# A change to a kernel

A Trainium2 kernel in raw Bass. Each change is traced through the code before it is run; then its result is given, and at the end why.

## The kernel

This version passes the check below. Parts that the changes do not touch are left out, as marked.

~~~python
from contextlib import ExitStack
import concourse.bass as bass
from concourse import mybir
ALU = mybir.AluOpType
ACT = mybir.ActivationFunctionType
AX = mybir.AxisListType
F32 = mybir.dt.float32
BF16 = mybir.dt.bfloat16
I32 = mybir.dt.int32
P = 128
B, T, D = 32, 256, 256
# ... lines 12 to 20 stand in the diff
        def psum(name, shape):
            return ctx.enter_context(nc.psum_tensor("A_" + name, shape, F32))
        def sem(name):
            return ctx.enter_context(nc.semaphore("A_" + name))
# ... lines 25 to 58 stand in the diff
            def copy_x(p, i, first):
                if not first:
                    pool.wait_ge(uT_done, p - 1)
                for c in range(2):
                    nc.gpsimd.tensor_copy(xn[:, i, c], res[:, p * 2 + c]).then_inc(xn_ready, 1)
            router.numbers(nc).then_inc(numbers, 1)
            for p in range(2):
                pool.wait_ge(x_loaded, 16 * p + 16)
                copy_x(p, p, True)
            with pool.Fori(1, NP // 2) as j:
                for i in range(2):
                    pool.wait_ge(x_loaded, j * 32 + (i + 1) * 16)
# ... lines 71 to 88 stand in the diff
            def transpose_theta(p):
                pe.wait_ge(tp_ready, p + 1)
                for t in range(NT):
# ... lines 92 to 97 stand in the diff
                                                start=t == 0, stop=t == NT - 1)
                last.then_inc(uT_done, 1)
            def transpose_u(p):
                pe.wait_ge(uT_ready, p + 1)
                pe.wait_ge(tT_ready, p + 1)
                for k in range(KD):
                    last = nc.tensor.transpose(ps_ut[:, k * L2:(k + 1) * L2], uT[:, k * P:(k + 1) * P], ident[:])
                last.then_inc(u_done, 1)
            def v_mm(p):
                pe.wait_ge(u_ready, p + 1)
                for k in range(KD):
                    last = nc.tensor.matmul(ps_v[:, 0:D], u[:, k], g_w[:, k], start=k == 0, stop=k == KD - 1)
                last.then_inc(v_done, 1)
            def out_mm(p, i):
                pe.wait_ge(v_ready, p + 1)
                pe.wait_ge(out_added, p)
                for t in range(NT):
                    for c in range(2):
# ... lines 116 to 142 stand in the diff
            v_mm(NP - 1)
# ... lines 144 to 153 stand in the diff
            def copy_uT(p):
                act.wait_ge(uT_done, p + 1)
                nc.scalar.activation(uT[:], ps_uT[:, 0:D], ACT.Copy).then_inc(uT_ready, 1)
            def copy_u(p):
                act.wait_ge(u_done, p + 1)
                nc.scalar.activation(u[:].rearrange("p k l -> p (k l)"), ps_ut[:, 0:KD * L2], ACT.Copy).then_inc(u_ready, 1)
            def copy_v(p):
                act.wait_ge(v_done, p + 1)
# ... lines 162 to 172 stand in the diff
                step(j * 2 + 2, 0)
            copy_theta(NP - 1, 1)
            copy_uT(NP - 1)
            copy_u(NP - 1)
            copy_v(NP - 1)
        @block.vector
        def _(dve):
            def copy_tp(p):
                dve.wait_ge(tp_done, p + 1)
                nc.vector.tensor_copy(tp[:], ps_tp[:]).then_inc(tp_ready, 1)
# ... lines 183 to 196 left out
def cross_attention_weights(nc, ctx, inner):
    shapes = {"wq": [P, KD, inner], "wk": [P, inner], "wv": [P, inner], "wo": [P, inner // P, D], "bo": [P, D]}
    w = {k: ctx.enter_context(nc.sbuf_tensor("B_" + k, shape, F32)) for k, shape in shapes.items()}
    return w, ctx.enter_context(nc.semaphore("B_w_loaded"))
def load_cross_attention_weights(sp, w, w_loaded, i):
    sp.dma_start(w["wq"][:], i["L0_xattn_Wq"].rearrange("(k p) n -> p k n", p=P)).then_inc(w_loaded, 16)
    sp.dma_start(w["wk"][:], i["L0_xattn_Wk"]).then_inc(w_loaded, 16)
    sp.dma_start(w["wv"][:], i["L0_xattn_Wv"]).then_inc(w_loaded, 16)
    sp.dma_start(w["wo"][:], i["L0_xattn_Wo"].rearrange("(k p) n -> p k n", p=P)).then_inc(w_loaded, 16)
    sp.dma_start(w["bo"][:], i["L0_xattn_bo"].rearrange("(a n) -> a n", a=1).partition_broadcast(P)).then_inc(w_loaded, 16)
def cross_attention(nc, res, ident, half, eps, ctxT, ctx_loaded, w, w_loaded):
    H, HD, S = 16, 64, ctxT.shape[2]
    INNER = H * HD
    MT = INNER // P
    Q = 4
    HQ = H // Q
    KB = 3
    G = 32
    U = T // (2 * G)
    GROUPS = [range(0, 3), range(3, 6), range(6, 8)]
    NQ = MT // 2
    with ExitStack() as ctx:
        def sb(name, shape, dt=F32):
            return ctx.enter_context(nc.sbuf_tensor("B_" + name, shape, dt))
        def psum(name, shape):
            return ctx.enter_context(nc.psum_tensor("B_" + name, shape, F32))
        wq, wk, wv, wo, bo = (w[k] for k in ("wq", "wk", "wv", "wo", "bo"))
# ... lines 224 to 227 left out
        xn = sb("xn", [P, NT, D])
        xT = sb("xT", [P, KD, T])
        qT = sb("qT", [P, MT, T])
        ctx_k = sb("ctx_k", [P, 2, S])
        ctx_v = sb("ctx_v", [P, KB * G])
# ... lines 233 to 239 stand in the diff
        oT = sb("oT", [P, MT, T])
        ps_s = [psum(f"ps_s{i}", [P, 2, 512]) for i in range(2)]
        ps_m = psum("ps_m", [P, 4, 512])
        def sem(name):
            return ctx.enter_context(nc.semaphore("B_" + name))
        stats, stats_seen, aggr, var_eps, rstd_ready, xn_ready, resid_ready, ctxk_ready, ctxv_ready, pads_ready, seen = map(
            sem, "stats stats_seen aggr var_eps rstd_ready xn_ready resid_ready ctxk_ready ctxv_ready pads_ready seen".split())
        s_done, av_done, q_done, k_done, v_done, xT_done, w_done = map(
# ... lines 248 to 255 stand in the diff
            def norm_scale(b):
                pool.wait_ge(aggr, b + 1)
                nc.gpsimd.tensor_tensor(veps[:], mv[:, :, 1], eps[:], ALU.add).then_inc(var_eps, 1)
                pool.wait_ge(var_eps, b + 1)
                nc.gpsimd.tensor_tensor(rstd[:], veps[:], half[:], ALU.pow).then_inc(rstd_ready, 1)
            def keep_residual(b):
                pool.wait_ge(xn_ready, b + 1)
# ... lines 263 to 265 left out
            def stage_keys(j, b, first=False):
                if not first:
                    pool.wait_ge(k_done, j * 3)
                    pool.sem_inc(seen)
                nc.gpsimd.tensor_copy(ctx_k[:], ctxT[:, b:b + 2] if first else ctxT[:, bass.ds(b, 2)]).then_inc(ctxk_ready, 1)
            def stage_values(b, first=False):
                if not first:
                    pool.wait_ge(v_done, b * 2)
                    pool.sem_inc(seen)
                nc.gpsimd.tensor_copy(ctx_v[:, 0:S], ctxT[:, b]).then_inc(ctxv_ready, 1)
# ... lines 276 to 280 left out
            nc.gpsimd.memset(prob[:], 0.0).then_inc(pads_ready, 1)
# ... lines 282 to 292 left out
        def _(pe):
            def transpose_x(b, bank):
                pe.wait_ge(xn_ready, b + 1)
                for k in range(KD):
                    for t in range(NT):
                        last = nc.tensor.transpose(ps_m[:, bank, k * T + t * P:k * T + (t + 1) * P],
                                                   xn[:, t, k * P:(k + 1) * P], ident[:])
                last.then_inc(xT_done, 1)
# ... lines 301 to 305 left out
            def project_q(n, bank):
                for i in range(2):
                    m = 2 * n + i
                    for k in range(KD):
                        last = nc.tensor.matmul(ps_m[:, bank, i * T:(i + 1) * T], wq[:, k, m * P:(m + 1) * P], xT[:, k],
                                                start=k == 0, stop=k == KD - 1)
                last.then_inc(q_done, 1)
            def project_v(kb, bank, col, last):
                for q in range(Q):
                    mm = nc.tensor.matmul(ps_m[q * G:(q + 1) * G, bank, col:col + HQ * HD], ctx_v[:, kb * G:(kb + 1) * G],
# ... lines 316 to 330 stand in the diff
                        for q in range(Q):
                            for c in range(2):
                                rows = slice(c * HD, (c + 1) * HD)
                                last = nc.tensor.matmul(ps_s[u % 2][q * G:(q + 1) * G, c, col:col + S],
                                                        qT[rows, r * Q + q, (2 * u + g) * G:(2 * u + g + 1) * G],
                                                        kT[rows, r * Q + q, par], start=True, stop=True)
                last.then_inc(s_done, 1)
            def values(b, par):
                pe.wait_ge(pT_ready, b * U + U)
                pe.wait_ge(v_ready, b * 2 + 2)
                for r in range(2):
                    for kb in range(KB):
                        for q in range(Q):
                            rows = slice(q * G, (q + 1) * G)
                            for c in range(2):
                                last = nc.tensor.matmul(ps_m[c * HD:(c + 1) * HD, q, r * T:(r + 1) * T], v[rows, par, kb, 2 * r + c],
# ... lines 347 to 354 stand in the diff
            def project_values(b, prev):
                pe.wait_ge(ctxv_ready, b + 1)
                if prev:
                    pe.wait_ge(res_ready, b * 2 - 3)
                project_v(0, 0, 0, False)
                project_v(1, 0, HQ * HD, True)
                if prev:
                    pe.wait_ge(res_ready, b * 2 - 2)
                project_v(2, 1, 0, True)
            def project_keys(j):
                pe.wait_ge(ctxk_ready, j + 1)
                project_k(0, 3)
                pe.wait_ge(xT_ready, j * 2 + 1)
# ... lines 368 to 370 left out
            def project_queries(b, keys):
                pe.wait_ge(xT_ready, b + 1)
                for n in range(NQ):
                    if n >= 2:
                        pe.wait_ge(q_ready, b * NQ + (n - 1))
# ... lines 376 to 405 stand in the diff
                project_k(g, g)
            transpose_x(0, 3)
            pe.wait_ge(k_ready, 3)
            pe.wait_ge(xT_ready, 1)
            for n in range(NQ):
                if n >= 2:
                    pe.wait_ge(q_ready, n - 1)
                project_q(n, 2 + n % 2)
            project_values(0, False)
            pe.wait_ge(q_ready, NQ)
# ... lines 416 to 434 stand in the diff
                ms = GROUPS[g]
                act.wait_ge(k_done, j * 3 + (g + 1))
                nc.scalar.activation(kT[:, ms[0]:ms[-1] + 1].rearrange("p m b s -> p (m b s)"), ps_m[:, bank, 0:len(ms) * 2 * S],
                                     ACT.Copy).then_inc(k_ready, 1)
# ... lines 439 to 443 left out
            def copy_x(b, bank):
                act.wait_ge(xT_done, b + 1)
                nc.scalar.activation(xT[:].rearrange("p k t -> p (k t)"), ps_m[:, bank], ACT.Copy).then_inc(xT_ready, 1)
            def copy_v(b, par, bank0, bank1):
                act.wait_ge(v_done, b * 2 + 1)
                nc.scalar.activation(v[:, par, 0:2].rearrange("p a h d -> p (a h d)"), ps_m[:, bank0], ACT.Copy).then_inc(v_ready, 1)
                act.wait_ge(v_done, b * 2 + 2)
                nc.scalar.activation(v[:, par, 2].rearrange("p h d -> p (h d)"), ps_m[:, bank1, 0:HQ * HD], ACT.Copy)\
                    .then_inc(v_ready, 1)
            def copy_oT(b):
                act.wait_ge(av_done, b + 1)
                for r in range(2):
                    nc.scalar.activation(oT[:, 4 * r:4 * r + 4], ps_m[:, :, r * T:(r + 1) * T], ACT.Copy).then_inc(oT_ready, 1)
            def body(b, par, prev=True, keys=None, more=True):
                nb = b + 1
                if prev:
# ... lines 460 to 471 stand in the diff
                    copy_q(nb)
                    copy_v(nb, 1 - par, 0, 1)
                    exponential(nb, 0)
            for g in range(3):
                copy_k(0, g, g)
            copy_x(0, 3)
# ... lines 478 to 489 left out
        def _(dve):
            def norm_stats(b):
                for t in range(NT):
                    last = nc.vector.bn_stats(st[:, t], res[:, b, t])
                last.then_inc(stats, 1)
                dve.wait_ge(stats, b + 1)
                dve.sem_inc(stats_seen)
                for t in range(NT):
                    last = nc.vector.bn_aggr(mv[:, t], st[:, t])
                last.then_inc(aggr, 1)
            def norm_apply(b):
                dve.wait_ge(rstd_ready, b + 1)
                dve.wait_ge(xT_done, b)
                dve.wait_ge(resid_ready, b)
                for t in range(NT):
                    last = nc.vector.tensor_scalar(xn[:, t], res[:, b, t], mv[:, t, 0:1], rstd[:, t:t + 1],
                                                   ALU.subtract, ALU.mult)
                last.then_inc(xn_ready, 1)
            def shift(b, u):
                sc = ps_s[u % 2][:, :, 0:HQ * S].rearrange("p g (h k) -> p g h k", k=S)
                m = mx[:, u % 2].rearrange("p (g h) -> p g h", g=2)
# ... lines 511 to 520 stand in the diff
                nc.vector.reciprocal(rinv[:, u], rsum[:, u]).then_inc(inv_ready, 1)
                dve.wait_ge(inv_ready, b * U + u + 1)
                nc.vector.tensor_tensor(p, p, rinv[:, u].unsqueeze(2).to_broadcast([P, 2 * HQ, S]), ALU.mult).then_inc(prob_ready, 1)
                dve.wait_ge(prob_ready, b * U + u + 1)
                if not first:
# ... lines 526 to 551 stand in the diff
                    shift(nb, 1)
# ... lines 553 to 567 stand in the diff
def expert_ffn(nc, res, ident, half, idx_d, rw_d, wgu_d, bgu_d, wdn_d, bdn_d, prefetch):
    E, NTOK = wgu_d.shape[0], idx_d.shape[0]
    TI = NTOK // P
    NB = NTOK // T
    with ExitStack() as ctx:
        def sb(name, shape, dt=F32):
            return ctx.enter_context(nc.sbuf_tensor("C_" + name, shape, dt))
        def psum(name, shape):
            return ctx.enter_context(nc.psum_tensor("C_" + name, shape, F32))
# ... lines 577 to 592 left out
        xn = sb("xn", [P, TI, D])
        xT = sb("xT", [P, KD, NTOK])
# ... lines 595 to 600 left out
        def sem(name):
            return ctx.enter_context(nc.semaphore("C_" + name))
        in_loaded, gu_loaded0, gu_loaded1, dn_loaded0, dn_loaded1, step, stats, aggr, var_eps, rstd_ready, xn_ready = map(
            sem, "in_loaded gu_loaded0 gu_loaded1 dn_loaded0 dn_loaded1 step stats aggr var_eps rstd_ready xn_ready".split())
        xT_done, xT_ready, coef_ready, cT_done, cT_ready, bias_done, acc_init = map(
            sem, "xT_done xT_ready coef_ready cT_done cT_ready bias_done acc_init".split())
        h_done, h_read, sig_ready, inter_step, inter_ready, d_done, d_read = map(
            sem, "h_done h_read sig_ready inter_step inter_ready d_done d_read".split())
# ... lines 609 to 769 left out
RET_H, RET_D = 16, 16
RET_U = 4
# ... lines 772 to 782 left out
def retention_weights(nc, ctx):
# ... lines 784 to 786 left out
    return w, ctx.enter_context(nc.semaphore("D_w_loaded"))
# ... lines 788 to 792 left out
def gated_retention(nc, res, ident, half, eps, w, w_loaded, prefetch):
    H, HD, U = RET_H, RET_D, RET_U
    HT = H // 2
    with ExitStack() as ctx:
        def sb(name, shape, dt=F32):
            return ctx.enter_context(nc.sbuf_tensor("D_" + name, shape, dt))
        def psum(name, shape):
            return ctx.enter_context(nc.psum_tensor("D_" + name, shape, F32))
        wqk, wvg, wgt, wo, upto, after, head_mask, block_mask, sel, nsel = (w[k] for k in (
# ... lines 802 to 817 left out
        xn = sb("xn", [P, NT, D])
        xT = sb("xT", [P, KD, T])
# ... lines 820 to 845 left out
        oT = sb("oT", [P, 2, T])
# ... lines 847 to 861 left out
        def sem(name):
            return ctx.enter_context(nc.semaphore("D_" + name))
        set_ready, stats, seen, aggr, var_eps, rstd_ready, xn_ready, resid_ready = map(
            sem, "set_ready stats seen aggr var_eps rstd_ready xn_ready resid_ready".split())
        xT_done, qk_done, vg_done, z_done, bc_done, bcT_done, qkT_done, qdT_done = map(
# ... lines 867 to 869 left out
        xT_ready, qk_raw, vg_raw, ssq_ready, ze_ready, zl_ready, dec_ready, qkT_ready, qdT_ready = map(
            sem, "xT_ready qk_raw vg_raw ssq_ready ze_ready zl_ready dec_ready qkT_ready qdT_ready".split())
        exp_ready, oT_ready, osq_ready, o_ready, eg_ready, yT_ready, norm_step = map(
# ... lines 873 to 875 left out
        y_step, y_ready, sg_ready, res_ready = map(sem, "y_step y_ready sg_ready res_ready".split())
# ... lines 877 to 967 left out
        def _(pe):
            def transpose_x(b):
                pe.wait_ge(xn_ready, b + 1)
                for k in range(KD):
                    for t in range(NT):
                        last = nc.tensor.transpose(ps_f[0][:, k * T + t * P:k * T + (t + 1) * P],
                                                   xn[:, t, k * P:(k + 1) * P], ident[:])
                last.then_inc(xT_done, 1)
            def project(b, t, w, bank, done):
                for k in range(KD):
                    last = nc.tensor.matmul(ps_f[bank][:], xT[:, k, t * P:(t + 1) * P], w[:, k], start=k == 0, stop=k == KD - 1)
                last.then_inc(done, 1)
# ... lines 980 to 1021 left out
            def values(b, n):
# ... lines 1023 to 1155 left out
        def _(act):
            def exponential(b, n):
                act.wait_ge(e_done, b * U + n + 1)
                nc.scalar.activation(dexp[:, n % 2], ps_e[:].rearrange("p a n -> p (a n)"), ACT.Exp).then_inc(exp_ready, 1)
            def copy_x(b):
                act.wait_ge(xT_done, b + 1)
                nc.scalar.activation(xT[:].rearrange("p k t -> p (k t)"), ps_f[0][:], ACT.Copy).then_inc(xT_ready, 1)
# ... lines 1163 to 1262 left out
        def _(dve):
            def norm_stats(b):
                for t in range(NT):
                    last = nc.vector.bn_stats(st[:, t], res[:, b, t])
                last.then_inc(stats, 1)
                dve.wait_ge(stats, b + 1)
                dve.sem_inc(seen)
                for t in range(NT):
                    last = nc.vector.bn_aggr(mv[:, t], st[:, t])
                last.then_inc(aggr, 1)
# ... lines 1273 to 1395 left out
def load_single_attention_weights(sp, nc, w, w_loaded, i):
# ... lines 1397 to 1404 left out
    S = w["bv"].shape[0]
    sp.dma_start(w["bv"][:, 0:D], i["L1_xattn_bv"].rearrange("(a n) -> a n", a=1).partition_broadcast(S)).then_inc(w_loaded, 16)
def cross_attention_and_tokens(nc, res, ident, ones, ctxT, w, w_loaded, logits, tok_scale, gate_bias, gammaT, betaT, gateT, x5_d, fin_late, x5_late, out_late, out):
    S = ctxT.shape[2]
# ... lines 1409 to 1411 left out
    with ExitStack() as ctx:
        def sb(name, shape, dt=F32):
            return ctx.enter_context(nc.sbuf_tensor("E_" + name, shape, dt))
        def psum(name, shape):
            return ctx.enter_context(nc.psum_tensor("E_" + name, shape, F32))
        def sem(name):
# ... lines 1418 to 1437 left out
        xn = sb("xn", [P, NT, D])
        xT = sb("xT", [P, KD, T])
# ... lines 1440 to 1444 left out
        prob = sb("prob", [P, NT, S])
# ... lines 1446 to 1459 left out
        set_ready, bias_ready, stats, seen, aggr, var_eps, rstd_ready, xn_ready, resid_ready, ctx_ready = map(
            sem, "set_ready bias_ready stats seen aggr var_eps rstd_ready xn_ready resid_ready ctx_ready".split())
        xT_done, k_done, kq_done, v_done, s_done, pT_done, o_done = map(
# ... lines 1463 to 1465 left out
        xT_ready, k_ready, kq_ready, v_ready, max_ready, exp_ready, pT_ready, inv_ready, res_ready = map(
# ... lines 1467 to 1521 left out
            def body(b, att, nxt, nxt2, sums, x5):
                if nxt2:
                    stage_context(b + 2)
                if nxt2 or sums:
                    norm_scale(b + 2, 0 if nxt2 else 1, 2 if sums else 1)
                if sums:
                    x5_scales(b - 1, b + 2, first=not x5)
                if nxt2:
                    keep_residual(b + 2)
# ... lines 1531 to 1542 left out
        def _(pe):
            def transpose_x(b):
                pe.wait_ge(xn_ready, b + 1)
                for k in range(KD):
                    for t in range(NT):
                        last = nc.tensor.transpose(ps_x[:, k, t * P:(t + 1) * P], xn[:, t, k * P:(k + 1) * P], ident[:])
                last.then_inc(xT_done, 1)
# ... lines 1550 to 1560 left out
            def project_v(b):
                pe.wait_ge(v_ready, b)
                nc.tensor.matmul(ps_v[0:S, 0:D + E], ctx_cur[:], wv[:], start=True, stop=True).then_inc(v_done, 1)
            def scores(b):
                pe.wait_ge(xT_ready, b + 1)
                pe.wait_ge(kq_ready, b + 1)
                for t in range(NT):
                    for k in range(KD):
                        nc.tensor.matmul(s_out[:, t], xT[:, k, t * P:(t + 1) * P], kq[:, k], start=t == 0 and k == 0, stop=k == KD - 1,
                                         skip_group_check=True)
                for k in range(KD):
                    last = nc.tensor.matmul(s_out[:, :, 0:S], bq_rows[:, k], kT[:, k].unsqueeze(1).to_broadcast([P, NT, S]),
                                            start=False, stop=k == KD - 1, skip_group_check=True)
                last.then_inc(s_done, 1)
# ... lines 1575 to 1579 left out
            def values(b):
                pe.wait_ge(pT_ready, b + 1)
                pe.wait_ge(v_ready, b + 1)
                pe.wait_ge(res_ready, b * NT)
                for t in range(NT):
                    last = nc.tensor.matmul(ps_o[:, t, 0:D + E], pT[:, t], v[:], start=True, stop=True)
                last.then_inc(o_done, 1)
# ... lines 1587 to 1621 left out
        def _(act):
            def copy_x(b):
                act.wait_ge(xT_done, b + 1)
                nc.scalar.activation(xT[:], ps_x[:], ACT.Copy).then_inc(xT_ready, 1)
# ... lines 1626 to 1633 left out
            def exponential(b):
                act.wait_ge(max_ready, b + 1)
                for t in range(NT):
                    nc.scalar.activation(prob[:, t], s_out[:, t, 0:S], ACT.Exp, bias=nmx[:, t:t + 1],
                                         accum_out=rsum[:, t:t + 1]).then_inc(exp_ready, 1)
# ... lines 1639 to 1668 left out
        def _(dve):
            def norm_stats(first, last_of):
                for i, b in enumerate((first, last_of)):
                    if b is not None:
                        for t in range(NT):
                            last = nc.vector.bn_stats(st[:, i, t], res[:, b, t])
                last.then_inc(stats, 1)
# ... lines 1676 to 1763 left out
        def sb(name, shape, dt=F32):
            return ctx.enter_context(nc.sbuf_tensor("R_" + name, shape, dt))
# ... lines 1766 to 1787 left out
def route(nc, ones, logits, tok_scale, gate_bias, before, table, capacity, xg, router, prefetch):
# ... lines 1789 to 1792 left out
    with ExitStack() as ctx:
        def sb(name, shape, dt=F32):
            return ctx.enter_context(nc.sbuf_tensor("G_" + name, shape, dt))
        def sem(name):
# ... lines 1797 to 1801 left out
        first = sb("first", [P, NTILE])
# ... lines 1803 to 1806 left out
        prob = sb("prob", [P, NTILE])
# ... lines 1808 to 1918 left out
def moe_ffn(nc, ident, half, gammaT, betaT, table, x5_d, xg, wi, wo, w_in, wi_d, wo_d, out, x5_late, out_late, capacity):
    E, _, I = wi_d.shape
    NTOK = x5_d.shape[0]
# ... lines 1922 to 1924 left out
    with ExitStack() as ctx:
        def sb(name, shape, dt=F32):
            return ctx.enter_context(nc.sbuf_tensor("H_" + name, shape, dt))
        def psum(name, shape):
            return ctx.enter_context(nc.psum_tensor("H_" + name, shape, F32))
        def sem(name):
            return ctx.enter_context(nc.semaphore("H_" + name))
# ... lines 1932 to 1946 left out
        stats, seen, aggr, var_eps, rstd_ready, ng_ready, xT_done, tok_ready, h_done, h_ready, d_done, sum_ready, fin_ready = map(
# ... lines 1948 to 1992 left out
            def body(e, u, more, more2):
                if more:
                    norm_scale(e * 2 + 1, EPS)
                norm_scale(e * 2 + 2 if more else E * 2 - 1, EPS / 4)
                keep_slots(e, u)
                if more2:
                    gather(e + 2, u, None)
                scatter(e)
# ... lines 2001 to 2013 left out
            def transpose(e):
                pe.wait_ge(ng_ready, e + 1)
                for k in range(KD):
                    for t in range(TI):
                        last = nc.tensor.transpose(ps_x[k][:, t * P:(t + 1) * P], ng[:, t, k * P:(k + 1) * P], ident[:])
                last.then_inc(xT_done, 1)
# ... lines 2020 to 2037 left out
            def body(e, u, j, first=False, more=True):
                pe.wait_ge(w_in[u], j * 32 + 32)
                pe.wait_ge(tok_ready, e + 1)
                for m in range(MI):
                    hidden(e, u, m, first)
                down(e, u, first, range(TI // 2))
                if more:
                    transpose(e + 1)
                down(e, u, first, range(TI // 2, TI))
# ... lines 2047 to 2061 left out
            def body(e, more):
                for m in range(MI):
                    act.wait_ge(h_done, e * MI + m + 1)
                    nc.scalar.activation(hT[:, m], ps_h[m % 2][:], ACT.Gelu).then_inc(h_ready, 1)
                if more:
                    tokens(e + 1)
# ... lines 2068 to 2072 left out
        def _(dve):
# ... lines 2074 to 2090 left out
            def after(e, u, n, first):
                for t in range(TI):
                    dve.wait_ge(d_done, e * TI + 2 * (t // 2) + 2)
                    nc.vector.scalar_tensor_tensor(xg[:, u, t], ps_d[t // 2][:, t % 2], slots[:, u, t, 1:2].bitcast(F32), xg[:, u, t],
                                                   ALU.mult, ALU.add).then_inc(sum_ready, 1)
                dve.wait_ge(sum_ready, e * TI + TI)
# ... lines 2097 to 2118 left out
def program(nc, i, out):
    with ExitStack() as ctx:
        res = ctx.enter_context(nc.sbuf_tensor("res", [P, B, NT, D], F32))
        ident = ctx.enter_context(nc.sbuf_tensor("ident", [P, P], F32))
# ... lines 2123 to 2125 left out
        NTOK, E = B * T, i["L1_ffn_wi"].shape[0]
        router = RouterNumbers(nc, ctx, NTOK // P, E, CAPACITY)
        ctxT = ctx.enter_context(nc.sbuf_tensor("ctxT", [P, B, i["ctxT"].shape[2]], F32))
        set_ready = ctx.enter_context(nc.semaphore("set_ready"))
        ctx_loaded = ctx.enter_context(nc.semaphore("ctx_loaded"))
        with nc.Block() as block:
            @block.gpsimd
            def _(pool):
# ... lines 2134 to 2137 left out
                nc.gpsimd.affine_select(out=ident[:], in_=ones[:], compare_op=ALU.is_equal, fill=0.0, base=0,
                                        pattern=[[-1, P]], channel_multiplier=1)
        with ExitStack() as cross:
            w, w_loaded = cross_attention_weights(nc, cross, i["L0_xattn_Wk"].shape[1])
# ... lines 2142 to 2148 stand in the diff
        gammaT = ctx.enter_context(nc.sbuf_tensor("gammaT", [P, KD], F32))
        betaT = ctx.enter_context(nc.sbuf_tensor("betaT", [P, KD], F32))
        fin_late = ctx.enter_context(nc.sbuf_tensor("fin_late", [P, 4, NT, D], F32))
        x5_late, out_late = (ctx.enter_context(nc.semaphore(name)) for name in ("x5_late", "out_late"))
# ... lines 2153 to 2178 left out
        I = wi_d.shape[2]
        xg = ctx.enter_context(nc.sbuf_tensor("xg", [P, 2, CAPACITY // P, D], F32))
        wi = ctx.enter_context(nc.sbuf_tensor("wi", [P, 2, KD, I], F32))
        wo = ctx.enter_context(nc.sbuf_tensor("wo", [P, 2, I // P, D], F32))
# ... lines 2183 to 2187 left out
        moe_ffn(nc, ident, half, gammaT, betaT, table, x5_d, xg, wi, wo, w_in, wi_d, wo_d, out, x5_late, out_late, CAPACITY)
CAPACITY = 512
def kernel(**inputs):
    import ml_dtypes
    import numpy as np
    import concourse.bacc as bacc
# ... lines 2194 to 2203 stand in the diff
    arrays["L0_ffn_gate_up"] = np.concatenate([w[..., ::2], w[..., 1::2]], -1)
    arrays["L0_ffn_gate_up_bias"] = np.concatenate([bias[:, ::2], bias[:, 1::2]], -1).reshape(len(bias), -1, P).transpose(2, 0, 1)
    for k in ("L1_xattn_bq", "L1_xattn_Wk", "L1_xattn_bk", "L1_xattn_Wv", "L1_xattn_bv", "L1_ffn_ln_gamma", "L1_ffn_ln_beta",
              "L1_ffn_wi", "L1_ffn_wo"):
        arrays[k] = given[k]
    arrays["L1_xattn_WvT"] = given["L1_xattn_Wv"].T
# ... lines 2210 to 2224 left out
    arrays = {k: np.ascontiguousarray(a) for k, a in arrays.items()}
# ... lines 2226 to 2230 left out
~~~

## The check

Each version is built for the chip and then run in the instruction-level simulator with its race detector on. The run must end, and the outputs must be finite and agree with the reference within bounds. A version can fail by a data race, a semaphore race, a deadlock, NaN or inf, wrong values, a read of memory that it has not written, or a refusal by the build. The simulator fills memory that was never written with NaN and refuses most reads of bytes that still belong to an earlier tile.

## Change 1, to the kernel above

~~~diff
--- before.py
+++ after.py
@@ -12,9 +12,10 @@
 NT = T // P
 KD = D // P
 LATENT = 64
-def linear_attention(nc, res, ident, x_in, wthT, wphT, wgT, prefetch, router):
+def linear_attention(nc, res, ident, x_in, xT_in, tp_in, wgT, prefetch, router):
     L2 = 2 * LATENT
     NP = B // 2
+    XB = 4
     with ExitStack() as ctx:
         def sb(name, shape, dt=F32):
             return ctx.enter_context(nc.sbuf_tensor("A_" + name, shape, dt))
@@ -25,34 +26,41 @@
         tp_w = sb("tp_w", [P, KD, L2])
         g_w = sb("g_w", [P, KD, D])
         xn = sb("xn", [P, 2, 2, NT, D])
-        xT = sb("xT", [P, 2, KD, T])
+        xT = sb("xT", [P, XB, 2, KD, T])
         tp = sb("tp", [P, NT, 2, 2, LATENT])
         thetaT = sb("thetaT", [L2, 2, T])
         uT = sb("uT", [L2, D])
         u = sb("u", [P, KD, L2])
         v = sb("v", [L2, D])
-        ps_xT = psum("ps_xT", [P, 2, KD, T])
         ps_tp = psum("ps_tp", [P, NT, 2, 2, LATENT])
         ps_uT = psum("ps_uT", [L2, 512])
         ps_ut = psum("ps_ut", [P, 512])
         ps_v = psum("ps_v", [L2, 512])
         ps_out = psum("ps_out", [P, 2, NT, D])
-        weights, x_loaded, xn_ready, xT_done, xT_ready, tp_done, tp_ready = map(
-            sem, "weights x_loaded xn_ready xT_done xT_ready tp_done tp_ready".split())
+        tp_loaded, g_loaded, x_loaded, xT_loaded0, xT_loaded1, xn_ready, tp_done, tp_ready = map(
+            sem, "tp_loaded g_loaded x_loaded xT_loaded0 xT_loaded1 xn_ready tp_done tp_ready".split())
+        xT_loaded = (xT_loaded0, xT_loaded1)
         tT_done, tT_ready, uT_done, uT_ready, u_done, u_ready, v_done, v_ready, out_done, out_added = map(
             sem, "tT_done tT_ready uT_done uT_ready u_done u_ready v_done v_ready out_done out_added".split())
         numbers = sem("numbers")
         block = ctx.enter_context(nc.Block())
         @block.sync
         def _(sp):
-            sp.dma_start(tp_w[:, :, 0:LATENT], wthT.rearrange("(k p) l -> p k l", p=P)).then_inc(weights, 16)
-            sp.dma_start(tp_w[:, :, LATENT:L2], wphT.rearrange("(k p) l -> p k l", p=P)).then_inc(weights, 16)
-            for c in range(NP):
-                if c:
-                    sp.wait_ge(x_loaded, 16 * c)
-                sp.dma_start(res[:, 2 * c:2 * c + 2], x_in[2 * c:2 * c + 2].rearrange("b (t p) d -> p b t d", p=P)).then_inc(x_loaded, 16)
-                if c == 0:
-                    sp.dma_start(g_w[:], wgT.rearrange("(k p) l -> p k l", p=P)).then_inc(weights, 16)
+            def load_xT(p):
+                sp.dma_start(xT[:, p % XB], xT_in[p]).then_inc(xT_loaded[p % 2], 16)
+            sp.dma_start(tp_w[:], tp_in).then_inc(tp_loaded, 16)
+            load_xT(0)
+            sp.dma_start(res[:, 0:2], x_in[:, 0:2]).then_inc(x_loaded, 16)
+            load_xT(1)
+            sp.dma_start(g_w[:], wgT.rearrange("(k p) l -> p k l", p=P)).then_inc(g_loaded, 16)
+            for p in range(1, NP):
+                sp.wait_ge(x_loaded, 16 * p)
+                sp.dma_start(res[:, 2 * p:2 * p + 2], x_in[:, 2 * p:2 * p + 2]).then_inc(x_loaded, 16)
+                if p + 1 < NP:
+                    sp.wait_ge(xT_loaded[(p + 1) % 2], 16 * ((p + 1) // 2))
+                    if p + 1 >= XB:
+                        sp.wait_ge(tp_done, p + 2 - XB)
+                    load_xT(p + 1)
             prefetch(sp)
         @block.gpsimd
         def _(pool):
@@ -71,18 +79,12 @@
                     copy_x(j * 2 + i, i, False)
         @block.tensor
         def _(pe):
-            def transpose_x(p, i):
-                for c in range(2):
-                    pe.wait_ge(xn_ready, p * 2 + (c + 1))
+            def project(p, slot, c, turn):
+                if c == 0:
+                    pe.wait_ge(xT_loaded[slot % 2], turn)
+                for t in range(NT):
                     for k in range(KD):
-                        for t in range(NT):
-                            last = nc.tensor.transpose(ps_xT[:, c, k, t * P:(t + 1) * P], xn[:, i, c, t, k * P:(k + 1) * P], ident[:])
-                    last.then_inc(xT_done, 1)
-            def project(p, c):
-                pe.wait_ge(xT_ready, p * 2 + (c + 1))
-                for t in range(NT):
-                    for k in range(KD):
-                        last = nc.tensor.matmul(ps_tp[:, t, :, c], xT[:, c, k, t * P:(t + 1) * P],
+                        last = nc.tensor.matmul(ps_tp[:, t, :, c], xT[:, slot, c, k, t * P:(t + 1) * P],
                                                 tp_w[:, k].rearrange("p (s l) -> p s l", s=2), start=k == 0, stop=k == KD - 1)
                 if c == 1:
                     last.then_inc(tp_done, 1)
@@ -92,6 +94,7 @@
                     last = nc.tensor.transpose(ps_ut[:, D + t * P:D + (t + 1) * P], tp[:, t, 0].rearrange("p c l -> p (c l)"), ident[:])
                 last.then_inc(tT_done, 1)
             def uT_mm(p, i):
+                pe.wait_ge(xn_ready, p * 2 + 2)
                 for t in range(NT):
                     for c in range(2):
                         last = nc.tensor.matmul(ps_uT[c * LATENT:(c + 1) * LATENT, 0:D], tp[:, t, 1, c], xn[:, i, c, t],
@@ -116,27 +119,36 @@
                         rows = slice(c * LATENT, (c + 1) * LATENT)
                         last = nc.tensor.matmul(ps_out[:, c, t], thetaT[rows, i, t * P:(t + 1) * P], v[rows], start=True, stop=True)
                 last.then_inc(out_done, 1)
-            def step(p, i, first=False):
-                transpose_x(p + 1, 1 - i)
+            def step(p, slot, turn, first=False):
+                i = slot % 2
                 uT_mm(p, i)
-                if not first:
+                if first:
+                    pe.wait_ge(tp_ready, p + 1)
+                else:
                     out_mm(p - 1, 1 - i)
-                project(p + 1, 0)
+                project(p + 1, (slot + 1) % XB, 0, turn)
                 transpose_u(p)
-                project(p + 1, 1)
+                project(p + 1, (slot + 1) % XB, 1, turn)
+                if first:
+                    pe.wait_ge(g_loaded, 16)
                 v_mm(p)
                 transpose_theta(p + 1)
-            pe.wait_ge(weights, 48)
-            transpose_x(0, 0)
-            project(0, 0)
-            project(0, 1)
+            pe.wait_ge(tp_loaded, 16)
+            project(0, 0, 0, 16)
+            project(0, 0, 1, 16)
             transpose_theta(0)
-            step(0, 0, first=True)
-            step(1, 1)
-            with pe.Fori(1, NP // 2 - 1) as j:
-                step(j * 2, 0)
-                step(j * 2 + 1, 1)
-            step(NP - 2, 0)
+            step(0, 0, 16, first=True)
+            step(1, 1, 32)
+            step(2, 2, 32)
+            step(3, 3, 48)
+            with pe.Fori(1, NP // XB - 1) as j:
+                step(j * 4, 0, j * 32 + 16)
+                step(j * 4 + 1, 1, j * 32 + 32)
+                step(j * 4 + 2, 2, j * 32 + 32)
+                step(j * 4 + 3, 3, j * 32 + 48)
+            step(NP - 4, 0, NP * 8 - 16)
+            step(NP - 3, 1, NP * 8)
+            step(NP - 2, 2, NP * 8)
             uT_mm(NP - 1, 1)
             out_mm(NP - 2, 0)
             transpose_u(NP - 1)
@@ -144,10 +156,6 @@
             out_mm(NP - 1, 1)
         @block.scalar
         def _(act):
-            def copy_x(p):
-                for c in range(2):
-                    act.wait_ge(xT_done, p * 2 + (c + 1))
-                    nc.scalar.activation(xT[:, c], ps_xT[:, c], ACT.Copy).then_inc(xT_ready, 1)
             def copy_theta(p, i):
                 act.wait_ge(tT_done, p + 1)
                 nc.scalar.activation(thetaT[:, i], ps_ut[:, D:D + T], ACT.Copy).then_inc(tT_ready, 1)
@@ -162,11 +170,9 @@
                 nc.scalar.activation(v[:], ps_v[:, 0:D], ACT.Copy, scale=D ** -0.5).then_inc(v_ready, 1)
             def step(p, i):
                 copy_theta(p, i)
-                copy_x(p + 1)
                 copy_uT(p)
                 copy_u(p)
                 copy_v(p)
-            copy_x(0)
             step(0, 0)
             with act.Fori(0, NP // 2 - 1) as j:
                 step(j * 2 + 1, 1)
@@ -233,7 +239,7 @@
         kT = sb("kT", [P, MT, 2, S])
         v = sb("v", [P, 2, KB, HQ, HD])
         mx = sb("mx", [P, 2, 2 * HQ])
-        prob = sb("prob", [P, 2, 2, HQ, KB * G])
+        prob = sb("prob", [P, U, 2, HQ, KB * G])
         rsum = sb("rsum", [P, U, 2 * HQ])
         rinv = sb("rinv", [P, U, 2 * HQ])
         pT = sb("pT", [P, KB, 2, 2 * U, 2, G])
@@ -248,8 +254,8 @@
             sem, "s_done av_done q_done k_done v_done xT_done w_done".split())
         exp_ready, pT_ready, oT_ready, q_ready, k_ready, v_ready, xT_ready = map(
             sem, "exp_ready pT_ready oT_ready q_ready k_ready v_ready xT_ready".split())
-        max_ready, sub_ready, sum_ready, inv_ready, prob_ready, res_ready, pe_seen = map(
-            sem, "max_ready sub_ready sum_ready inv_ready prob_ready res_ready pe_seen".split())
+        max_ready, sub_ready, sum_ready, inv_ready, prob_ready, res_ready = map(
+            sem, "max_ready sub_ready sum_ready inv_ready prob_ready res_ready".split())
         block = ctx.enter_context(nc.Block())
         @block.gpsimd
         def _(pool):
@@ -316,15 +322,7 @@
                                           wv[:].rearrange("p (r q n) -> p q r n", r=2, q=Q)[:, q], start=True, stop=True)
                 if last:
                     mm.then_inc(v_done, 1)
-            def project_values(b, bank0, bank1, free0, free1):
-                pe.wait_ge(ctxv_ready, b + 1)
-                free0()
-                project_v(0, bank0, 0, False)
-                project_v(1, bank0, HQ * HD, True)
-                free1()
-                project_v(2, bank1, 0, True)
             def scores(u, par):
-                pe.sem_inc(pe_seen)
                 for g in range(2):
                     for r in range(2):
                         col = (2 * g + r) * S
@@ -347,8 +345,9 @@
                                                         pT[rows, kb, c, :, r], start=kb == 0, stop=kb == KB - 1)
                 last.then_inc(av_done, 1)
             def project_out(b, t, bank):
-                pe.wait_ge(oT_ready, b * 2 + 2)
                 for m in range(MT):
+                    if t == 0 and m % (MT // 2) == 0:
+                        pe.wait_ge(oT_ready, b * 2 + 1 + m // (MT // 2))
                     last = nc.tensor.matmul(ps_m[:, bank, 0:D], oT[:, m, t * P:(t + 1) * P], wo[:, m],
                                             start=m == 0, stop=m == MT - 1)
                 last.then_inc(w_done, 1)
@@ -376,30 +375,33 @@
                     elif keys is not None:
                         pe.wait_ge(k_ready, keys * 3 + 2 + n)
                     project_q(n, 2 + n % 2)
-            def body(b, par, prev=True, keys=None, more=True):
-                nb = b + 1
+            def body(b):
+                nb, prev, more = b + 1, b > 0, b + 1 < B
+                keys = nb // 2 if more and nb % 2 == 0 else None
                 pe.wait_ge(sub_ready, b * U + 1)
-                scores(2, par)
+                scores(2, b % 2)
                 pe.wait_ge(sub_ready, b * U + 2)
-                scores(3, par)
+                scores(3, b % 2)
                 if prev:
                     project_out(b - 1, 0, 0)
+                if more:
+                    transpose_x(nb, 2)
+                if prev:
                     project_out(b - 1, 1, 1)
                 if more:
-                    transpose_x(nb, 2)
                     if keys is not None:
                         project_keys(keys)
                     project_queries(nb, keys)
                     project_values(nb, prev)
                     pe.wait_ge(sub_ready, b * U + 3)
                     pe.wait_ge(q_ready, nb * NQ + NQ)
-                    scores(0, 1 - par)
+                    scores(0, nb % 2)
                     pe.wait_ge(sub_ready, b * U + 4)
-                    scores(1, 1 - par)
+                    scores(1, nb % 2)
                     pe.wait_ge(v_ready, nb * 2 + 2)
                 else:
                     pe.wait_ge(res_ready, b * 2)
-                values(b, par)
+                values(b, b % 2)
             pe.wait_ge(w_loaded, 80)
             pe.wait_ge(ctxk_ready, 1)
             for g in range(3):
@@ -416,19 +418,14 @@
             scores(0, 0)
             scores(1, 0)
             pe.wait_ge(v_ready, 2)
-            body(0, 0, prev=False)
-            body(1, 1, keys=1)
-            with pe.Fori(1, B // 2 - 1) as j:
-                body(j * 2, 0)
-                body(j * 2 + 1, 1, keys=j + 1)
-            body(B - 2, 0)
-            body(B - 1, 1, more=False)
+            for b in range(B):
+                body(b)
             project_out(B - 1, 0, 0)
             project_out(B - 1, 1, 1)
         @block.scalar
         def _(act):
             def exponential(b, u):
-                p = prob[:, u % 2].rearrange("p g h k -> p (g h) k")[:, :, 0:S]
+                p = prob[:, u].rearrange("p g h k -> p (g h) k")[:, :, 0:S]
                 act.wait_ge(sub_ready, b * U + u + 1)
                 nc.scalar.activation(p, p, ACT.Exp, scale=HD ** -0.5).then_inc(exp_ready, 1)
             def copy_k(j, g, bank):
@@ -460,12 +457,11 @@
                     copy_oT(b - 1)
                 exponential(b, 1)
                 exponential(b, 2)
+                exponential(b, 3)
                 if more:
                     copy_x(nb, 2)
                 if keys is not None:
                     copy_k(keys, 0, 3)
-                exponential(b, 3)
-                if keys is not None:
                     copy_k(keys, 1, 2)
                     copy_k(keys, 2, 3)
                 if more:
@@ -511,10 +507,10 @@
                 dve.wait_ge(s_done, b * U + u + 1)
                 nc.vector.tensor_reduce(m, sc, AX.X, ALU.max).then_inc(max_ready, 1)
                 dve.wait_ge(max_ready, b * U + u + 1)
-                nc.vector.tensor_tensor(prob[:, u % 2, :, :, 0:S], sc, m.unsqueeze(3).to_broadcast([P, 2, HQ, S]),
+                nc.vector.tensor_tensor(prob[:, u, :, :, 0:S], sc, m.unsqueeze(3).to_broadcast([P, 2, HQ, S]),
                                         ALU.subtract).then_inc(sub_ready, 1)
             def normalise(b, u, first=False):
-                p = prob[:, u % 2].rearrange("p g h k -> p (g h) k")[:, :, 0:S]
+                p = prob[:, u].rearrange("p g h k -> p (g h) k")[:, :, 0:S]
                 dve.wait_ge(exp_ready, b * U + u + 1)
                 nc.vector.tensor_reduce(rsum[:, u], p, AX.X, ALU.add).then_inc(sum_ready, 1)
                 dve.wait_ge(sum_ready, b * U + u + 1)
@@ -526,26 +522,26 @@
                     dve.wait_ge(av_done, b)
                 for c in range(2):
                     last = nc.vector.transpose(pT[:, :, c, 2 * u:2 * u + 2].rearrange("p a g r j -> p (g r) a j"),
-                                               prob[:, u % 2, c].rearrange("p h (a j) -> p h a j", j=G))
+                                               prob[:, u, c].rearrange("p h (a j) -> p h a j", j=G))
                 last.then_inc(pT_ready, 1)
             def add_out(b, t):
                 dve.wait_ge(w_done, b * 2 + t + 1)
                 nc.vector.tensor_tensor(res[:, b, t], res[:, b, t], ps_m[:, t, 0:D], ALU.add).then_inc(res_ready, 1)
-            def body(b, first=False, more=True):
+            def body(b, first=False, more=True, stats=True):
                 nb = b + 1
-                if more:
-                    norm_stats(nb)
-                normalise(b, 0, first)
-                normalise(b, 1, first)
                 if more:
                     norm_apply(nb)
                 shift(b, 2)
                 shift(b, 3)
+                normalise(b, 0, first)
+                normalise(b, 1, first)
                 normalise(b, 2, first)
                 if not first:
                     dve.wait_ge(resid_ready, b)
                     add_out(b - 1, 0)
                     add_out(b - 1, 1)
+                if stats:
+                    norm_stats(nb + 1)
                 normalise(b, 3, first)
                 if more:
                     shift(nb, 0)
@@ -553,15 +549,14 @@
             dve.wait_ge(pads_ready, 2)
             norm_stats(0)
             norm_apply(0)
+            norm_stats(1)
             shift(0, 0)
             shift(0, 1)
             body(0, first=True)
-            body(1)
-            with dve.Fori(1, B // 2 - 1) as j:
-                body(j * 2)
-                body(j * 2 + 1)
-            body(B - 2)
-            body(B - 1, more=False)
+            with dve.Fori(1, B - 2) as b:
+                body(b)
+            body(B - 2, stats=False)
+            body(B - 1, more=False, stats=False)
             dve.wait_ge(resid_ready, B)
             for t in range(NT):
                 add_out(B - 1, t)
@@ -2142,7 +2137,7 @@
             def prefetch_cross(sp):
                 sp.dma_start(ctxT[:], i["ctxT"].rearrange("b p s -> p b s")).then_inc(ctx_loaded, 16)
                 load_cross_attention_weights(sp, w, w_loaded, i)
-            linear_attention(nc, res, ident, i["x"], i["L0_attn_W_thetaT"], i["L0_attn_W_phiT"], i["L0_attn_W_gT"], prefetch_cross, router)
+            linear_attention(nc, res, ident, i["x"], i["xT"], i["L0_attn_tp"], i["L0_attn_W_gT"], prefetch_cross, router)
             cross_attention(nc, res, ident, half, eps, ctxT, ctx_loaded, w, w_loaded)
         before = ctx.enter_context(nc.sbuf_tensor("before", [P, P], F32))
         gateT = ctx.enter_context(nc.sbuf_tensor("gateT", [P, KD, E], F32))
@@ -2194,10 +2189,13 @@
     from concourse.bass_utils import run_bass_kernel_spmd
     nc = bacc.Bacc("TRN2", target_bir_lowering=False, num_devices=1)
     given = {k: np.asarray(v) for k, v in inputs.items()}
-    arrays = {k: given[k] for k in ("x", "L0_xattn_Wq", "L0_xattn_Wk", "L0_xattn_Wv", "L0_xattn_Wo", "L0_xattn_bo")}
+    arrays = {k: given[k] for k in ("L0_xattn_Wq", "L0_xattn_Wk", "L0_xattn_Wv", "L0_xattn_Wo", "L0_xattn_bo")}
     arrays["ctxT"] = given["ctx_512"].transpose(0, 2, 1)
-    for k in ("L0_attn_W_theta", "L0_attn_W_phi", "L0_attn_W_g"):
-        arrays[k + "T"] = given[k].T
+    arrays["x"] = given["x"].reshape(B, NT, P, D).transpose(2, 0, 1, 3)
+    arrays["xT"] = given["x"].reshape(B // 2, 2, T, KD, P).transpose(0, 4, 1, 3, 2)
+    tp = np.concatenate([given["L0_attn_W_theta"], given["L0_attn_W_phi"]], 0)
+    arrays["L0_attn_tp"] = tp.T.reshape(KD, P, 2 * LATENT).transpose(1, 0, 2)
+    arrays["L0_attn_W_gT"] = given["L0_attn_W_g"].T
     for k in ("L0_ffn_router_indices", "L0_ffn_routing_weights", "L0_ffn_down_proj", "L0_ffn_down_proj_bias"):
         arrays[k] = given[k]
     w, bias = given["L0_ffn_gate_up_proj"], given["L0_ffn_gate_up_proj_bias"]
~~~

### Trace

1. The hunks in order.
- Linear attention signature and `XB = 4`; `xT` grows from 4 to 16 KiB a partition; `ps_xT` and `xT_done`/`xT_ready` go. `weights` splits into `tp_loaded` and `g_loaded`; `xT_loaded0/1` are new.
- SP: loads of `xT_in` and relaid `x_in`.
- PE in A: `transpose_x` goes, `project` takes slot and turn, `uT_mm` gains an `xn_ready` wait, `step` is unrolled by four. ACT in A loses `copy_x`.
- B: `prob` goes from 2 to U=4 slots (6 to 12 KiB); `pe_seen` goes; `project_out` splits its `oT_ready` wait; PE body is a Python loop with `transpose_x` between the two `project_out` calls.
- B, ACT: `exponential(b, 3)` moves ahead of `copy_x`. B, DVE: `norm_stats` moves one batch ahead, shifts precede normalises.
- Host: new layouts for `x`, `xT` and `L0_attn_tp`.

2. Host layouts. `tp` is [128, 256]; `.T.reshape(KD, P, 128).transpose(1, 0, 2)` gives [P, KD, 128], with element (p,k,l) = W[l, k*128+p], as `tp_w` held before. `x` becomes [P, B, NT, D], matching `res[p,b,t,d]`. `xT` becomes [16, P, 2, KD, T], matching one slot `xT[:, s]`. The shapes agree.

3. Do the `xT_loaded` counts match? Load q is load number q//2+1 on its parity, so it needs 16*(q//2+1).
- Step 0 projects 1 and waits 16. Step 1 projects 2 and waits 32. Step 2 projects 3, 32. Step 3 projects 4, 48.
- In the loop j=1,2: pair 4j+1 needs 32j+16, 4j+2 needs 32j+32, 4j+3 needs 32j+32, 4j+4 needs 32j+48. All are as written.
- Tail with NP=16: pair 13 needs 112 = NP*8-16; pairs 14 and 15 need 128.

Could two DMAs in flight share one semaphore, the case the Trainium skill's DMA page warns of? SP waits `16 * ((p + 1) // 2)` before load p+1: load 2 waits 16 on parity 0, load 3 waits 16 on parity 1, load 15 waits 112. One is in flight per semaphore.

4. Can a load overwrite a live slot? Load p+1 replaces pair p-3, whose projection raises `tp_done` to p-2; the wait is `p + 2 - XB` = p-2. Load 4 waits 1 and load 15 waits 12. That is enough.

5. Who now protects what the removed transposes covered? `uT_mm` reads `xn[:, i]` and waits `xn_ready` p*2+2, both halves of the pair. Pool refills the slot after `uT_done` p-1, which is `uT_mm(p-2)`. `ps_tp` is overwritten by `project(p + 1, ...)` after `transpose_theta(p)` has waited `tp_ready` p+1. DVE rewrites `tp` after `tp_done`, which follows `uT_mm(p)` in PE order, and matmuls complete in program order. `g_w` is first read in `v_mm(0)`, behind `g_loaded` 16. `tp_w` is behind `tp_loaded`.

6. Bank `ps_ut` is shared by theta columns and u columns. `transpose_u(p)` waits `tT_ready` p+1; `transpose_theta(p+1)` follows `v_mm(p)`, which waits `u_ready`. No PE write meets an ACT read in that bank.

7. Space. A grows 12 KiB: `res` 64, cross weights 25, A buffers about 34, `ctxT` not above 12 since S fits in 96 columns; well under 208 KiB apart from the unseen router table. B grows 6 KiB and drops no needed buffer. PSUM only shrinks.

8. B, DVE stats. `norm_stats(1)` runs after `norm_apply(0)`, which waited `rstd_ready` 1, so Pool has read the old `mv`. Body b applies nb, then computes stats of nb+1. Loop b=1..29 makes stats 3..31; `body(0)` makes 2; bodies 30 and 31 make none. `norm_apply(nb)` at b=0 waits `xT_done` 1 and `resid_ready` 1, neither needing anything later in DVE's body. The middle of Pool's body is left out; its printed waits (`aggr`, `var_eps`, `k_done`, `v_done`, `xn_ready`) look back to earlier work.

9. B, `prob` slots. `memset(prob[:])` covers all four, and `pads_ready` 2 is awaited by DVE. Body b runs `shift(b,2)` and `shift(b,3)` into slots 2 and 3, last read by DVE's own normalises of b-1. `exponential(b, 3)` waits `sub_ready` 4b+4, produced before DVE normalises. PE's `scores(3)` waits `sub_ready` 4b+2 from the previous DVE body. No cycle appears.

10. B, banks of `ps_m` after reordering. `transpose_x(nb, 2)` comes after both `oT_ready` waits of `project_out(b - 1, 0, 0)`, so bank 2 is free. `project_values(nb)` waits `res_ready` 2b-1 for bank 0 and 2b for bank 1, matching the adds of b-1. `values(b)` comes after `v_ready` and `q_ready`.

11. The split wait itself. `project_out` now has `if t == 0 and m % (MT // 2) == 0: pe.wait_ge(oT_ready, b * 2 + 1 + m // (MT // 2))`. MT=8, so m=0 waits 2b+1 and m=4 waits 2b+2. For oT data this is right: the first ACT copy fills `oT[:, 0:4]`.

What does ACT read meanwhile? `copy_oT` runs `activation(oT[:, 4 * r:4 * r + 4], ps_m[:, :, r * T:(r + 1) * T], ...)`. Its second copy reads columns 256..511 of all four banks, bank 0 included. With b=0: `oT_ready` reaches 1, PE writes `ps_m[:, 0, 0:256]` for m=0..3, and ACT's r=1 copy reads `ps_m[:, 0, 256:512]`. Bytes are disjoint, but bank and all quadrants are the same. The Trainium skill's PSUM page says a TensorE write with a ScalarE read in one bank and quadrant raises a collision, disjoint columns included, and must be guarded by bank.

12. Could something else order them? In body b, `scores(2)` and `scores(3)` precede `project_out`, but wait only on `sub_ready`, which DVE produced without ACT's second copy. They may delay PE in time, not order it. At the tail, `project_out(B - 1, 0, 0)` follows `values(31)` directly: PE waits for `oT_ready` 63, raised by the r=0 copy, and ACT starts the r=1 copy of 4x256 columns at that moment. PE's four matmuls into bank 0 land beside it. The overlap there is near certain.

13. Weighing. The A pipeline counts, layouts and DVE reorder hold. The only fault found is the half-way `oT_ready` wait, open between PE and ACT on bank 0 from the first batch and really overlapping at the last. Values would otherwise be right, so the forecast is a PSUM bank conflict reported by the race detector.

Verdict before the run: it fails with a data race (chance of passing: 10 in 100).

### Result

The version failed with a data race.

~~~text
PsumBankConflict: PSUM bank conflict (core 0): PE WRITE(B_ps_m) and the earlier Activation READ(B_ps_m) both use PSUM bank 4, partitions 0-31, and nothing orders them: the earlier instruction is Activation instruction #88 and engine PE is only synchronized with Activation instructions through #87.
Prior Instruction I-8820 : ACT Activation out=[dt.float32@B_oT_set+1024:[[2048, 128], [1, 1024]]] in=[dt.float32@B_ps_m_set+256:[[2048, 128], [512, 4], [1, 256]], 0, 1, 0] func=ActivationFunctionType.Copy  update:S[B_oT_ready]++1
Current Instruction I-1261 :  PE Matmult wait:S[B_oT_ready]>=1 out=[dt.float32@B_ps_m_set:[[2048, 128], [1, 256]]] in=[dt.float32@B_wo_set:[[2048, 128], [1, 256]], dt.float32@B_oT_set:[[2048, 128], [1, 128]]] start_tensor_calc=True stop_tensor_calc=False tile_size=(128, 128) tile_position=(0, 0) 
~~~

## Trying a fix

Steps 11 and 12 found this fault. PE's `oT_ready` >= 1 covers Activation #87, the r=0 copy; #88, the +256 read, is the r=1 copy. PSUM bank 4 is `ps_m` bank 0. The first write must wait for both copies, `b * 2 + 2`.

~~~diff
--- before.py
+++ after.py
@@ -346,7 +346,6 @@
                 last.then_inc(av_done, 1)
             def project_out(b, t, bank):
+                pe.wait_ge(oT_ready, b * 2 + 2)
                 for m in range(MT):
-                    if t == 0 and m % (MT // 2) == 0:
-                        pe.wait_ge(oT_ready, b * 2 + 1 + m // (MT // 2))
                     last = nc.tensor.matmul(ps_m[:, bank, 0:D], oT[:, m, t * P:(t + 1) * P], wo[:, m],
                                             start=m == 0, stop=m == MT - 1)
~~~

Both copies of `copy_oT` now finish before PE writes any `ps_m` bank, so bank 0 is guarded in every batch and at the tail. ACT raises both counts without needing `project_out`, so no cycle forms, and no space changes. `transpose_x(nb, 2)` stays covered too. The remaining risk is a later fault in the reordered DVE and PE bodies or in left-out lines, which the early stop hid; the traced counts there hold. Chance of passing: 88 in 100.

The patched version passed the check.

The run confirms the cause: with `oT_ready` awaited at `b * 2 + 2` before the matmuls, the check passes, so the doubt about a fault hidden behind the first ends for the simulator; the patched version was not run on a chip. The patch cures the fault. It gives up the split wait, and with it the chance for the matmuls of m=0 to 3 to run beside the r=1 copy. The change's other hunks stay, none tested alone.

## Why change 1 failed

The deciding rule, on the Trainium skill's PSUM page, is that accesses of two engines must be ordered per bank and quadrant; disjoint columns do not help. Before the change, `project_out` waited for `oT_ready` at `b * 2 + 2` ahead of its first matmul, after both copies. A chip would be harmed when the accesses overlap: the PSUM page measured an error status and wrong read data (this kernel not run there).

The trace in hindsight. The forecast was right. Step 11 decided it: it set the early wait against the r=1 copy reading bank 0, and step 12 found that the `sub_ready` waits order nothing between the pair. Step 8 rested partly on Pool's left-out body, step 7 on an unseen router size, and step 12's near-certain overlap at the last batch on left-out ACT tail lines. The patched version passed the check with the same loads, buffers, counts and DVE order, so in the simulator the doubts of steps 7 and 8 are closed. Neither run shows the overlap in time of step 12, because the message reports only that nothing orders the pair.

To carry over. When one wait on a PSUM evacuation is split so that PE may write after the first copy, check also which banks and quadrants the remaining copies still read; that the columns are disjoint, or that the SBUF data needed is already filled, is not enough.
